# A change to a kernel

A Trainium2 kernel in Tile for eight cores. Each change is traced through the code before it is run; then its result is given, and at the end why.

## The inputs

From the reference program:

~~~python
kernel_name = 'mk_conv_preact_d2_conv_nhwc512_r2_6c1608'
~~~

The reference program's inputs, by name, type and shape, before any split over the cores:

~~~text
x: bfloat16 [8, 32, 32, 256]
L0_conv_qkv_w: bfloat16 [768, 256]
L0_conv_qkv_b: bfloat16 [768]
L0_conv_bias_table: bfloat16 [225, 16]
L1_conv_W: bfloat16 [256, 256]
L1_conv_b: bfloat16 [256]
~~~

## The kernel

This version passes the check below.

~~~python
import numpy as np
import ml_dtypes
from concourse import mybir
import concourse.bass as bass
from concourse.masks import make_identity
from concourse.replica_groups import get_cc_xor_peer_info
ALU = mybir.AluOpType
ACT = mybir.ActivationFunctionType
BF = mybir.dt.bfloat16
F32 = mybir.dt.float32
GROUP = [list(range(8))]
def input_shard_spec():
    return {"x": (None, "hbm", ("core_a", "core_b"), None)}
def _consts():
    sel = np.zeros((128, 128), np.float32)
    for j in range(64):
        for w in range(2):
            sel[(7 - j // 8) * 15 + 7 - j % 8, w * 64 + j] = 1.0
    gm = np.kron(np.eye(16), np.full((8, 8), 1.0 / 8192.0)).astype(np.float32)
    half = (np.arange(128) % 32 < 16).astype(np.float32)
    f = np.zeros((128, 132), np.float32)
    f[:, :128] = gm
    f[:, 128] = half
    f[:, 129] = 1.0 - half
    f[:, 130] = 1e-5
    mask = np.zeros((8, 128, 64), np.float32)
    for core in range(8):
        for w in range(2):
            wr, wc = 2 * (core % 2) + w, core // 2
            reg = np.zeros((8, 8))
            if wr == 3:
                reg[4:, :] += 2
            if wc == 3:
                reg[:, 4:] += 1
            reg = reg.reshape(64)
            mask[core, w * 64:(w + 1) * 64] = -100.0 * (reg[:, None] != reg[None, :])
    return sel.astype(ml_dtypes.bfloat16), f, mask.astype(ml_dtypes.bfloat16)
def kernel(tc, ins, outs):
    nc = tc.nc
    out = outs[0]
    x = ins["x"]
    qkv_w, qkv_b = ins["L0_conv_qkv_w"], ins["L0_conv_qkv_b"]
    btab, lw, lb = ins["L0_conv_bias_table"], ins["L1_conv_W"], ins["L1_conv_b"]
    sel_np, fc_np, mask_np = _consts()
    sel_d = nc.inline_tensor(sel_np, name="c_sel")
    fc_d = nc.inline_tensor(fc_np, name="c_f32")
    mask_d = nc.inline_tensor(mask_np, name="c_mask")
    units = [(t, 1) for t in range(8)]
    db = [nc.dram_tensor(f"db{u}", [n, 32, 32, 256], BF) for u, (_, n) in enumerate(units)]
    pid = nc.sync.partition_id()
    with (
        tc.sbuf_pool(name="const", bufs=1) as cp,
        tc.sbuf_pool(name="work", bufs=2) as wp,
        tc.psum_pool(name="spsum", bufs=1) as sp,
        tc.psum_pool(name="wpsum", bufs=1) as pp,
    ):
        nc.scalar.preload_act_table_set("natural_log_exp_and_others")
        xs = cp.tile([128, 8, 256], BF, name="xs")
        xr = x.rearrange("t r c d -> (r c) t d")
        nc.sync.dma_start(out=xs[:, 0:4, :], in_=xr[:, 0:4, :])
        nc.scalar.dma_start(out=xs[:, 4:8, :], in_=xr[:, 4:8, :])
        ones_t = cp.tile([128, 1], BF, name="ones_t")
        nc.gpsimd.memset(ones_t[:], 1.0)
        onesr = cp.tile([1, 128], BF, name="onesr")
        nc.gpsimd.memset(onesr[:], 1.0)
        ident = cp.tile([128, 128], BF, name="ident")
        make_identity(nc, ident[:])
        vx = [cp.tile([128, 2, 16, 17], BF, name=f"vx{i}") for i in range(2)]
        for v in vx:
            nc.gpsimd.memset(v[:, :, :, 16:17], 1.0)
        wraw = cp.tile([128, 6, 256], BF, name="wraw")
        nc.sync.dma_start(out=wraw[:], in_=qkv_w.rearrange("(a p) c -> p a c", p=128))
        fc = cp.tile([128, 132], F32, name="fc")
        nc.sync.dma_start(out=fc[:], in_=fc_d[:])
        sel = cp.tile([128, 128], BF, name="sel")
        nc.sync.dma_start(out=sel[:], in_=sel_d[:])
        mk = cp.tile([128, 64], BF, name="mk")
        nc.sync.dma_start(out=mk[:], in_=mask_d[bass.ds(pid, 1)].rearrange("a p f -> (a p) f"))
        qb = cp.tile([1, 256], BF, name="qb")
        nc.sync.dma_start(out=qb[:], in_=bass.AP(tensor=qkv_b[:].tensor, offset=0, ap=[[0, 1], [1, 256]]))
        vb = cp.tile([128, 256], BF, name="vb")
        lraw = cp.tile([128, 2, 256], BF, name="lraw")
        lbr = cp.tile([1, 256], BF, name="lbr")
        bg = cp.tile([113, 1024], BF, name="bg")
        gm, m_e, m_o, eps = fc[:, 0:128], fc[:, 128:129], fc[:, 129:130], fc[:, 130:131]
        xv = [cp.tile([128, 2, 256], BF, name=f"xv{p}") for p in range(4)]
        x1 = [cp.tile([128, 2, 256], BF, name=f"x1_{p}") for p in range(4)]
        xT = [cp.tile([128, 8, 128], BF, name=f"xT{h}") for h in range(2)]
        wT = [cp.tile([128, 768], BF, name=f"wT{h}") for h in range(2)]
        lT = cp.tile([128, 2, 256], BF, name="lT")
        bm = cp.tile([128, 4, 4, 64], BF, name="bm")
        rz = cp.tile([128, 8, 16], F32, name="rz")
        qs = cp.tile([128, 2], F32, name="qs")
        qp = cp.tile([1, 256], BF, name="qp")
        gat1 = cp.tile([128, 8, 32], F32, name="gat1")
        gat2 = [cp.tile([128, 8, 8 if p < 3 else 9], F32, name=f"gat2_{p}") for p in range(4)]
        gatf = cp.tile([128, 8, 32], F32, name="gatf")
        gath = cp.tile([128, 8, 2048], BF, name="gath")
        oall = cp.tile([128, 8, 256], BF, name="oall")
        onesf = cp.tile([128, 1], F32, name="onesf")
        nc.gpsimd.memset(onesf[:], 1.0)
        flag = cp.tile([1, 1], mybir.dt.int32, name="flag")
        st = {}
        place = {"q": "X", "av0": "X", "stat1": "X", "st2p": "Y", "av1": "Y", "qsp": "Y", "gs": "W", "v": 0, "fill": "Z", "h": "Z", "x1T": "Z", "ltp": "Z", "bsel0": "Y", "bsel1": "Z"}
        def bank(name, dt=F32, at=None):
            at = place.get(name, "W") if at is None else at
            shape = [128, 512 if dt == F32 else 1024]
            if isinstance(at, int):
                return sp.tile(shape, dt, name=f"{name}_{at}", offset=2048 * at)
            return pp.tile(shape, dt, name=name, tag=at)
        def gs_reduce(key, gat, n):
            s = wp.tile([128, n], F32, name=f"s{n}")
            st["red", key] = nc.vector.tensor_reduce(out=s[:], in_=gat[:].rearrange("p r f -> p f r"), axis=mybir.AxisListType.X, op=ALU.add)
            st["s", key] = s
        def gs_mm(key, n):
            ps = bank("gs", at={"g1": "Y", 2: 1}.get(key))
            nc.tensor.matmul(ps[:, 0:n], lhsT=gm, rhs=st["s", key][:, 0:n], start=True, stop=True)
            st["gs", key] = ps
        def gs_var(key, n):
            n2, ps = n // 2, st["gs", key]
            m = wp.tile([128, n2], F32, name=f"m{n}")
            nc.vector.tensor_copy(m[:], ps[:, 0:n2])
            v = wp.tile([128, n2], F32, name=f"v{n}")
            nc.vector.tensor_tensor(out=v[:], in0=m[:], in1=m[:], op=ALU.mult)
            nc.vector.tensor_tensor(out=v[:], in0=ps[:, n2:n], in1=v[:], op=ALU.subtract)
            st["mv", key] = (m, v)
        def gs_rstd(key, n):
            m, v = st["mv", key]
            r = wp.tile([128, n // 2], F32, name=f"r{n}")
            nc.scalar.activation(out=v[:], in_=v[:], func=ACT.Ln, bias=eps)
            nc.scalar.activation(out=r[:], in_=v[:], func=ACT.Exp, scale=-0.5)
            st["r", key] = r
        def gs_shift(key, n):
            m, _ = st["mv", key]
            b = wp.tile([128, n // 2], F32, name=f"b{n}")
            nc.vector.scalar_tensor_tensor(out=b[:], in0=m[:], scalar=-1.0, in1=st["r", key][:], op0=ALU.mult, op1=ALU.mult)
            st["b", key] = b
        with tc.collective(
            replica_groups=GROUP,
            shared_outs=[d[:] for d in db] + [gat1[:]] + [g[:] for g in gat2],
            sems=13,
        ) as cc, tc.manual_schedule():
            sq = [cp.tile([128, n, 256], BF, name=f"sq{k}") for k, n in enumerate((4, 2, 2))]
            nc.vector.tensor_tensor(out=sq[0][:], in0=xs[:, 0:4, :], in1=xs[:, 0:4, :], op=ALU.mult)
            nc.vector.tensor_tensor(out=sq[1][:], in0=xs[:, 4:6, :], in1=xs[:, 4:6, :], op=ALU.mult)
            nc.scalar.activation(out=sq[2][:], in_=xs[:, 6:8, :], func=ACT.Square)
            stat1_ps = bank("stat1")
            xTp = [sp.tile([128, 1024], BF, name=f"xTp{h}", offset=2048 * h) for h in range(2)]
            wTp = [sp.tile([128, 1024], BF, name=f"wTp{h}", offset=4096 + 2048 * h) for h in range(2)]
            def stat1(s, k, t0, n, off):
                for t in range(t0, t0 + n):
                    for hf in range(2):
                        col = k * 16 + hf * 8 + t
                        nc.tensor.matmul(stat1_ps[:, col:col + 1], lhsT=s[:, t - off, hf * 128:(hf + 1) * 128], rhs=ones_t[:], start=True, stop=True)
            def xtr(hf, ts):
                for t in ts:
                    nc.tensor.transpose(xTp[hf][:, t * 128:(t + 1) * 128], xs[:, t, hf * 128:(hf + 1) * 128], ident[:])
            stat1(xs, 0, 0, 4, 0)
            xtr(0, range(4))
            stat1(sq[0], 1, 0, 4, 0)
            stat1(xs, 0, 4, 4, 0)
            stat1(sq[1], 1, 4, 2, 4)
            stat1(sq[2], 1, 6, 2, 6)
            st1 = cp.tile([128, 32], F32, name="st1")
            nc.vector.tensor_copy(st1[:], stat1_ps[:, 0:32])
            inc = cc.remote_dma_broadcast_einops(gat1[:], st1[:], remote_sem=cc.sems[0], repeat="R p f -> S p R f")
            cc.wait_inc(cc.sems[0], inc, acquire=[gat1[:]])
            bsrc = btab[:, :].tensor
            for lo, n in ((0, 112), (112, 1)):
                nc.gpsimd.dma_start(
                    out=bg[lo:lo + n, :].rearrange("p (a b) -> p a b", a=8),
                    in_=bass.AP(tensor=bsrc, offset=lo * 16, ap=[[16, n], [240, 8], [1, 128]]))
            nc.gpsimd.tensor_copy(qp[:].rearrange("p (tt g e) -> p g tt e", tt=2, g=4), qb[:].rearrange("p (g tt e) -> p g tt e", tt=2, g=4))
            nc.gpsimd.dma_start(out=vb[:], in_=bass.AP(tensor=qkv_b[:].tensor, offset=512, ap=[[0, 128], [1, 256]]))
            nc.gpsimd.dma_start(out=lraw[:], in_=lw.rearrange("(a p) c -> p a c", p=128))
            nc.gpsimd.dma_start(out=lbr[:], in_=bass.AP(tensor=lb[:].tensor, offset=0, ap=[[0, 1], [1, 256]]))
            def fill(n, at=None):
                ps = bank("fill", at=at)
                for _ in range(n):
                    nc.tensor.matmul(ps[:], lhsT=ident[:], rhs=xs[:, 0:2, :].rearrange("p a b -> p (a b)"), start=True, stop=True)
            def wtr(hf):
                for a in range(6):
                    c0 = (a // 2) * 256
                    if a < 4:
                        dst = wTp[hf][:, c0:c0 + 256].rearrange("p (tt g e) -> p g tt e", tt=2, g=4)[:, 2 * (a % 2):2 * (a % 2) + 2]
                        idn = ident[:].rearrange("p (g tt e) -> p g tt e", g=2, tt=2)
                    else:
                        dst = wTp[hf][:, a * 128:(a + 1) * 128]
                        idn = ident[:]
                    nc.tensor.transpose(dst, wraw[:, a, hf * 128:(hf + 1) * 128], idn)
            xtr(0, range(4, 8))
            nc.scalar.copy(xT[0][:], xTp[0][:].rearrange("p (t k) -> p t k", t=8))
            xtr(1, range(8))
            wtr(0)
            gs_reduce("g1", gat1, 32)
            gs_mm("g1", 32)
            nc.vector.tensor_copy(xT[1][:], xTp[1][:].rearrange("p (t k) -> p t k", t=8))
            nc.scalar.copy(wT[0][:, 256:768], wTp[0][:, 256:768])
            wtr(1)
            gs_var("g1", 32)
            gs_rstd("g1", 32)
            for hf in range(2):
                nc.vector.tensor_scalar(out=wT[hf][:, 0:256], in0=wTp[hf][:, 0:256], scalar1=0.25, scalar2=None, op0=ALU.mult)
            nc.scalar.copy(wT[1][:, 256:768], wTp[1][:, 256:768])
            gs_shift("g1", 32)
            r1, b1 = st["r", "g1"], st["b", "g1"]
            fill(3)
            def xn_stage(p, engs):
                xn = cp.tile([128, 2, 256], BF, name=f"xn{p}")
                st[p, "xn"] = xn
                for k, (hf, im) in enumerate(((0, 0), (1, 0), (0, 1), (1, 1))):
                    c = hf * 8 + 2 * p + im
                    o, i = xn[:, hf, im * 128:(im + 1) * 128], xT[hf][:, 2 * p + im, :]
                    if engs[k] == "A":
                        nc.scalar.activation(out=o, in_=i, func=ACT.Identity, scale=r1[:, c:c + 1], bias=b1[:, c:c + 1])
                    else:
                        e = nc.gpsimd if engs[k] == "P" else nc.vector
                        e.tensor_scalar(out=o, in0=i, scalar1=r1[:, c:c + 1], scalar2=b1[:, c:c + 1], op0=ALU.mult, op1=ALU.add)
            def proj(p, names="kq"):
                xn = st[p, "xn"]
                for nm in names:
                    base = 256 if nm == "k" else 0
                    dst = bank(nm)
                    st[p, nm + "ps"] = dst
                    for tt in range(2):
                        for hf in range(2):
                            w = wT[hf][:, base + tt * 128:base + (tt + 1) * 128]
                            nc.tensor.matmul(dst[:, tt * 256:(tt + 1) * 256], lhsT=w, rhs=xn[:, hf, :], start=(hf == 0), stop=(hf == 1))
            def proj_v(p, at=None):
                xn = st[p, "xn"]
                psv = bank("v", at=at)
                st[p, "vps"] = psv
                for im in range(2):
                    for hf in range(2):
                        nc.tensor.matmul(psv[:, im * 256:(im + 1) * 256], lhsT=xn[:, hf, im * 128:(im + 1) * 128], rhs=wT[hf][:, 512:768], start=(hf == 0), stop=(hf == 1))
            def evac_k(p):
                keo = wp.tile([128, 2, 512], BF, name="keo")
                st[p, "keo"] = keo
                for eo, m in enumerate((m_e, m_o)):
                    nc.scalar.activation(out=keo[:, eo, :], in_=st[p, "kps"][:], func=ACT.Copy, scale=m)
            def evac_q(p):
                q = wp.tile([128, 2, 256], BF, name="q")
                st[p, "q"] = q
                nc.vector.tensor_tensor(out=q[:], in0=st[p, "qps"][:].rearrange("p (a b) -> p a b", a=2), in1=qs[:, :, None].to_broadcast([128, 2, 256]), op=ALU.add)
            def evac_v(p):
                o, i = vx[p % 2][:, :, :, 0:16], st[p, "vps"][:].rearrange("p (a h d) -> p a h d", a=2, h=16)
                if p == 0:
                    nc.scalar.copy(o, i)
                else:
                    nc.vector.tensor_copy(o, i)
            def xv_stage(p):
                nc.gpsimd.tensor_tensor(out=xv[p][:, 0, :], in0=xs[:, 2 * p, :], in1=vb[:], op=ALU.add)
                for w in range(2):
                    nc.gpsimd.tensor_tensor(out=xv[p][(1 - w) * 64:(2 - w) * 64, 1, :], in0=xs[w * 64:(w + 1) * 64, 2 * p + 1, :], in1=vb[w * 64:(w + 1) * 64, :], op=ALU.add)
            def scores(p):
                sb = sp.tile([128, 4, 2, 4, 64], F32, name="sb", offset=0)
                st[p, "sb"] = sb
                keo, q = st[p, "keo"], st[p, "q"]
                for c in range(4):
                    for g in range(4):
                        nc.tensor.matmul(
                            sb[c * 32:(c + 1) * 32, g].rearrange("p a b c -> p a (b c)"), lhsT=ident[g * 32:(g + 1) * 32, g * 32:(g + 1) * 32],
                            rhs=bm[g * 32:(g + 1) * 32, c].rearrange("p h i -> p (h i)")[:, None, :].to_broadcast([32, 2, 256]),
                            start=True, stop=False, skip_group_check=True)
                for im in range(2):
                    for tt in range(2):
                        for eo in range(2):
                            for w in range(2):
                                for g in range(4):
                                    o = tt * 256 + im * 128 + w * 64
                                    nc.tensor.matmul(
                                        sb[w * 64:(w + 1) * 64, g, im, tt * 2 + eo, :],
                                        lhsT=keo[g * 32:(g + 1) * 32, eo, o:o + 64],
                                        rhs=q[g * 32:(g + 1) * 32, tt, im * 128 + w * 64:im * 128 + w * 64 + 64],
                                        start=False, stop=True, skip_group_check=True)
            def expo(p, im):
                at = wp.tile([128, 4, 4, 64], BF, name=f"at{im}")
                st[p, "at", im] = at
                nc.scalar.activation(out=at[:], in_=st[p, "sb"][:, :, im], func=ACT.Exp)
            def av_mm(p):
                for w in range(2):
                    st[p, "av", w] = bank(f"av{w}")
                for h in range(16):
                    for im in range(2):
                        for w in range(2):
                            c = w ^ im
                            nc.tensor.matmul(
                                st[p, "av", w][c * 64:(c + 1) * 64, h * 17:h * 17 + 17],
                                lhsT=st[p, "at", im][w * 64:(w + 1) * 64, h // 4, h % 4, :],
                                rhs=vx[p % 2][w * 64:(w + 1) * 64, im, h, :],
                                start=True, stop=True)
            def norm(p, mid=lambda: None, late=lambda: None):
                ws = range(2)
                a3 = [st[p, "av", w][:, 0:272].rearrange("p (h d) -> p h d", h=16) for w in ws]
                y = [wp.tile([128, 256], BF, name=f"y{w}") for w in ws]
                for w in ws:
                    nc.vector.reciprocal(rz[:, 2 * p + w, :], a3[w][:, :, 16])
                mid()
                for w in ws:
                    nc.vector.tensor_tensor(out=y[w][:].rearrange("p (h d) -> p h d", h=16), in0=a3[w][:, :, 0:16], in1=rz[:, 2 * p + w, :, None].to_broadcast([128, 16, 16]), op=ALU.mult)
                late()
                for im in range(2):
                    for w in ws:
                        c = w ^ im
                        nc.vector.tensor_tensor(out=x1[p][w * 64:(w + 1) * 64, im, :], in0=y[w][c * 64:(c + 1) * 64, :], in1=xv[p][c * 64:(c + 1) * 64, im, :], op=ALU.add)
            def squares(p, eng):
                sq1 = wp.tile([128, 2, 256], BF, name="sq1")
                st[p, "sq1"] = sq1
                eng.tensor_tensor(out=sq1[:], in0=x1[p][:], in1=x1[p][:], op=ALU.mult)
            def stats2(p):
                ps = bank("st2p")
                for k, src in enumerate((x1[p], st[p, "sq1"])):
                    for im in range(2):
                        for hf in range(2):
                            c = k * 4 + hf * 2 + im
                            nc.tensor.matmul(ps[:, c:c + 1], lhsT=src[:, im, hf * 128:(hf + 1) * 128], rhs=ones_t[:], start=True, stop=True)
                st2 = wp.tile([128, 8 if p < 3 else 9], F32, name=f"st2_{p // 3}")
                if p == 3:
                    nc.tensor.matmul(ps[:, 8:9], lhsT=st["ok"][:], rhs=ones_t[:], start=True, stop=True)
                nc.vector.tensor_copy(st2[:], ps[:, 0:8 if p < 3 else 9])
                inc = cc.remote_dma_broadcast_einops(gat2[p][:], st2[:], remote_sem=cc.sems[1 + p], repeat="R p f -> S p R f")
                cc.wait_inc(cc.sems[1 + p], inc, acquire=[gat2[p][:]])
            def rows_ok():
                z = rz[:].rearrange("p t h -> p (t h)")
                ok = [wp.tile([128, 128], BF, name=f"ok{k}") for k in range(2)]
                st["ok"] = ok[0]
                nc.gpsimd.tensor_scalar(out=ok[0][:], in0=z, scalar1=1e20, scalar2=None, op0=ALU.is_le)
                nc.gpsimd.tensor_scalar(out=ok[1][:], in0=z, scalar1=1e-15, scalar2=None, op0=ALU.is_ge)
                nc.gpsimd.tensor_tensor(out=ok[0][:], in0=ok[0][:], in1=ok[1][:], op=ALU.mult)
            def set_flag():
                ps = bank("okp")
                nc.tensor.matmul(ps[0:1, 0:1], lhsT=st["s", 3][:, 8:9], rhs=onesf[:], start=True, stop=True)
                nc.vector.tensor_scalar(out=flag[:], in0=ps[0:1, 0:1], scalar1=131071.5, scalar2=None, op0=ALU.is_lt)
            def x1_tr(p, split=False):
                st[p, "x1n"] = wp.tile([128, 2, 2, 128], BF, name="x1n")
                one = None if split else bank("x1T", BF, at=0 if p == 2 else None)
                for im in range(2):
                    ps = bank("x1T", BF, at=(2, "Z")[im]) if split else one
                    st[p, "x1T", im] = ps
                    for hf in range(2):
                        j = hf * 2 + im
                        nc.tensor.transpose(ps[:, j * 128:(j + 1) * 128], x1[p][:, im, hf * 128:(hf + 1) * 128], ident[:])
            def x1_norm(p, im, engs):
                x1n, r2, b2, x1T = st[p, "x1n"], st["r", p], st["b", p], st[p, "x1T", im]
                for hf in range(2):
                    j = hf * 2 + im
                    o, i = x1n[:, im, hf, :], x1T[:, j * 128:(j + 1) * 128]
                    if engs[hf] == "A":
                        nc.scalar.activation(out=o, in_=i, func=ACT.Identity, scale=r2[:, j:j + 1], bias=b2[:, j:j + 1])
                    else:
                        nc.vector.tensor_scalar(out=o, in0=i, scalar1=r2[:, j:j + 1], scalar2=b2[:, j:j + 1], op0=ALU.mult, op1=ALU.add)
            def linear(p, im, split=False):
                if im == 0 or split:
                    st[p, "hps"] = bank("h", at="XY"[im] if split else {1: 3, 2: 1}.get(p))
                h = st[p, "hps"][:, im * 256:(im + 1) * 256]
                st[p, "h", im] = h
                nc.tensor.matmul(h, lhsT=onesr[:], rhs=lbr[:], start=True, stop=False)
                for hf in range(2):
                    nc.tensor.matmul(h, lhsT=st[p, "x1n"][:, im, hf, :], rhs=lT[:, hf, :], start=False, stop=(hf == 1))
            def send(unit, o):
                t0, n = units[unit]
                for arm in tc.SwitchCoreId(engines=[mybir.EngineType.Pool], n=128):
                    r = arm.logical % 8
                    pe = get_cc_xor_peer_info(arm.logical, r)
                    dst = db[unit][:, (r % 2) * 16:(r % 2) * 16 + 16, (r // 2) * 8:(r // 2) * 8 + 8, :].rearrange("n r c d -> r c n d")
                    cc.remote_dma(dst, o, remote_sem=cc.sems[5 + unit], pid=pe.peer_pid, routing_id=pe.peer_routing_id, dma_engine_mask=pe.peer_dma_mask)
                    if r == 0:
                        k = sum(bin(get_cc_xor_peer_info(arm.logical + k, k).peer_dma_mask).count("1") for k in range(8))
                        cc.wait_inc(cc.sems[5 + unit], k, acquire=[db[unit][:]])
            def store(t, skip=0):
                nc.sync.dma_start(
                    out=out[t].rearrange("h w c -> (h w c)").rearrange("(a b) -> a b", a=64),
                    in_=db[t][0].rearrange("h w c -> (h w c)").rearrange("(a b) -> a b", a=64), cond=(pid + skip == 0))
            def lif(p, im):
                t = 2 * p + im
                h = st[p, "h", im]
                u = wp.tile([128, 256], F32, name=f"u{im}")
                st["u", t] = u
                if t == 0:
                    nc.vector.tensor_copy(u[:], h)
                else:
                    nc.vector.scalar_tensor_tensor(out=u[:], in0=st["v"][:], scalar=0.5, in1=h, op0=ALU.mult, op1=ALU.add)
                if t < 7:
                    v = wp.tile([128, 256], F32, name="vs")
                    nc.vector.scalar_tensor_tensor(out=v[:], in0=u[:], scalar=2.0, in1=u[:], op0=ALU.is_lt, op1=ALU.mult)
                    st["v"] = v
            def spike(p, im, eng, dst=None):
                t = 2 * p + im
                u = st["u", t]
                if dst is not None:
                    nc.vector.scalar_tensor_tensor(out=dst, in0=u[:], scalar=2.0, in1=x1[p][:, im, :], op0=ALU.is_ge, op1=ALU.add)
                    return
                o = wp.tile([128, 256], BF, name=f"o{im}")
                if eng is nc.gpsimd:
                    spk = wp.tile([128, 256], BF, name="spk")
                    eng.tensor_scalar(out=spk[:], in0=u[:], scalar1=2.0, scalar2=None, op0=ALU.is_ge)
                    eng.tensor_tensor(out=o[:], in0=spk[:], in1=x1[p][:, im, :], op=ALU.add)
                else:
                    eng.scalar_tensor_tensor(out=o[:], in0=u[:], scalar=2.0, in1=x1[p][:, im, :], op0=ALU.is_ge, op1=ALU.add)
                send(t, o[:])
            xn_stage(0, "ADDD")
            proj(0, "k")
            ps = bank("qsp")
            for tt in range(2):
                nc.tensor.matmul(ps[:, tt:tt + 1], lhsT=qp[:, tt * 128:(tt + 1) * 128], rhs=onesr[:, 0:1], start=True, stop=True)
            nc.vector.tensor_scalar(out=qs[:], in0=ps[:, 0:2], scalar1=0.25, scalar2=None, op0=ALU.mult)
            proj(0, "q")
            evac_k(0)
            evac_q(0)
            for half in range(2):
                ps = bank(f"bsel{half}")
                for cc_ in range(2):
                    c = half * 2 + cc_
                    for k in range(2):
                        for g in range(4):
                            o = ps[g * 32:(g + 1) * 32, cc_ * 256:(cc_ + 1) * 256]
                            if k == 0:
                                nc.tensor.matmul(o, lhsT=sel[0:113, c * 32:(c + 1) * 32], rhs=bg[:].rearrange("p (i g h) -> p i g h", g=4, h=4)[:, :, g, :], start=True, stop=False, skip_group_check=True)
                            else:
                                nc.tensor.matmul(o, lhsT=ident[:, c * 32:(c + 1) * 32], rhs=mk[:, :, None].to_broadcast([128, 64, 4]), start=False, stop=True, skip_group_check=True)
                o, i = bm[:, half * 2:half * 2 + 2].rearrange("p c h i -> p c i h"), ps[:].rearrange("p (c i h) -> p c i h", c=2, h=4)
                if half == 0:
                    nc.scalar.copy(o, i)
                else:
                    nc.vector.tensor_copy(o, i)
            for p in range(1, 4):
                xn_stage(p, "PPPP")
                xv_stage(p - 1)
            xv_stage(3)
            proj_v(0, at="W")
            evac_v(0)
            for i in range(3):
                a, b = i - 1, i - 2
                scores(i)
                expo(i, 0)
                expo(i, 1)
                proj(i + 1, "k")
                evac_k(i + 1)
                proj(i + 1, "q")
                evac_q(i + 1)
                if i == 0:
                    ltp = bank("ltp", BF)
                    for hf in range(2):
                        for k in range(2):
                            nc.tensor.transpose(ltp[:, hf * 256 + k * 128:hf * 256 + (k + 1) * 128], lraw[:, k, hf * 128:(hf + 1) * 128], ident[:])
                    nc.vector.tensor_copy(lT[:], ltp[:, 0:512].rearrange("p (a b) -> p a b", a=2))
                if i < 2:
                    fill(2, "Y")
                if a >= 0:
                    stats2(a)
                if b >= 0:
                    linear(b, 0)
                    linear(b, 1)
                    lif(b, 0)
                    spike(b, 0, nc.gpsimd)
                proj_v(i + 1)
                av_mm(i)
                if a >= 0:
                    fill(1, 1)
                    gs_reduce(a, gat2[a], 8)
                    gs_mm(a, 8)
                    fill(2, 1)
                evac_v(i + 1)
                if b >= 0:
                    lif(b, 1)
                    spike(b, 1, nc.gpsimd)
                    store(0)
                    store(1)
                def mid():
                    gs_var(a, 8)
                    gs_rstd(a, 8)
                    x1_tr(a)
                def late():
                    gs_shift(a, 8)
                    if a == 0:
                        x1_norm(a, 0, "AA")
                if a >= 0:
                    norm(i, mid, late)
                else:
                    norm(i)
                squares(i, nc.vector)
                if a == 0:
                    x1_norm(a, 1, "DD")
            scores(3)
            expo(3, 0)
            expo(3, 1)
            fill(4, "W")
            stats2(2)
            x1_norm(1, 0, "DD")
            x1_norm(1, 1, "AA")
            linear(1, 0)
            lif(1, 0)
            fill(1, "W")
            av_mm(3)
            spike(1, 0, nc.vector)
            store(2)
            linear(1, 1)
            norm(3)
            rows_ok()
            gs_reduce(2, gat2[2], 8)
            squares(3, nc.vector)
            fill(3, "W")
            gs_mm(2, 8)
            stats2(3)
            x1_tr(2)
            x1_tr(3, split=True)
            gs_var(2, 8)
            gs_rstd(2, 8)
            lif(1, 1)
            gs_shift(2, 8)
            x1_norm(2, 0, "AA")
            x1_norm(2, 1, "AA")
            spike(1, 1, nc.vector)
            store(3)
            fill(2, "W")
            gs_reduce(3, gat2[3], 9)
            gs_mm(3, 8)
            gs_var(3, 8)
            gs_rstd(3, 8)
            linear(2, 0)
            linear(2, 1)
            lif(2, 0)
            gs_shift(3, 8)
            x1_norm(3, 0, "AA")
            linear(3, 0, split=True)
            x1_norm(3, 1, "DD")
            set_flag()
            spike(2, 0, nc.vector)
            linear(3, 1, split=True)
            lif(2, 1)
            spike(2, 1, nc.vector)
            lif(3, 0)
            spike(3, 0, nc.vector)
            lif(3, 1)
            spike(3, 1, nc.vector)
        redo = nc.values_load(flag[0:1, 0:1], min_val=0, max_val=1)
        with tc.If(redo > 0):
            with tc.collective(replica_groups=GROUP, shared_outs=[gatf[:], gath[:]], sems=2) as cc2:
                idf = cp.tile([128, 128], F32, name="idf")
                nc.vector.tensor_copy(idf[:], ident[:])
                def safe_exp(p, im):
                    at = wp.tile([128, 4, 4, 64], BF, name=f"at{im}")
                    st[p, "at", im] = at
                    for c in range(8):
                        g, k = c // 2, 2 * (c % 2)
                        sc = wp.tile([128, 128], F32, name="sc")
                        nc.vector.tensor_copy(sc[:].rearrange("p (h i) -> p h i", h=2), st[p, "sb"][:, g, im, k:k + 2, :])
                        ps = bank("scT")
                        nc.tensor.transpose(ps[:, 0:128], sc[:], idf[:])
                        pw = ps[:, 0:128].rearrange("p (w j) -> p w j", w=2)
                        mx = wp.tile([128, 2], F32, name="mx")
                        nc.vector.tensor_reduce(out=mx[:], in_=pw, axis=mybir.AxisListType.X, op=ALU.max)
                        d = wp.tile([128, 2, 64], F32, name="d")
                        nc.vector.tensor_tensor(out=d[:], in0=pw, in1=mx[:, :, None].to_broadcast([128, 2, 64]), op=ALU.subtract)
                        e = wp.tile([128, 128], BF, name="e")
                        nc.scalar.activation(out=e[:], in_=d[:].rearrange("p w j -> p (w j)"), func=ACT.Exp)
                        pb = bank("eT", BF)
                        nc.tensor.transpose(pb[:, 0:128], e[:], ident[:])
                        nc.vector.tensor_copy(at[:, g, k:k + 2, :], pb[:, 0:128].rearrange("p (h i) -> p h i", h=2))
                stf = cp.tile([128, 32], F32, name="stf")
                for p in range(4):
                    proj(p)
                    proj_v(p)
                    evac_k(p)
                    evac_q(p)
                    evac_v(p)
                    scores(p)
                    for im in range(2):
                        safe_exp(p, im)
                    av_mm(p)
                    norm(p)
                    squares(p, nc.vector)
                    ps = bank("stf")
                    for k, src in enumerate((x1[p], st[p, "sq1"])):
                        for im in range(2):
                            for hf in range(2):
                                c = k * 4 + hf * 2 + im
                                nc.tensor.matmul(ps[:, c:c + 1], lhsT=src[:, im, hf * 128:(hf + 1) * 128], rhs=ones_t[:], start=True, stop=True)
                    nc.vector.tensor_copy(stf[:].rearrange("p (k q j) -> p k q j", k=2, q=4)[:, :, p], ps[:, 0:8].rearrange("p (k j) -> p k j", k=2))
                inc = cc2.remote_dma_broadcast_einops(gatf[:], stf[:], remote_sem=cc2.sems[0], repeat="R p f -> S p R f")
                cc2.wait_inc(cc2.sems[0], inc, acquire=[gatf[:]])
                gs_reduce("f", gatf, 32)
                gs_mm("f", 32)
                gs_var("f", 32)
                gs_rstd("f", 32)
                gs_shift("f", 32)
                for p in range(4):
                    st["r", p] = st["r", "f"][:, p * 4:(p + 1) * 4]
                    st["b", p] = st["b", "f"][:, p * 4:(p + 1) * 4]
                    x1_tr(p)
                    for im in range(2):
                        x1_norm(p, im, "AA")
                    for im in range(2):
                        linear(p, im)
                    for im in range(2):
                        lif(p, im)
                        spike(p, im, nc.vector, dst=oall[:, 2 * p + im, :])
                inc = cc2.remote_dma_broadcast_einops(gath[:], oall[:].rearrange("p t c -> p (t c)"), remote_sem=cc2.sems[1], repeat="R p f -> S p R f")
                cc2.wait_inc(cc2.sems[1], inc, acquire=[gath[:]])
                for t in range(8):
                    for r in range(8):
                        nc.sync.dma_start(
                            out=out[t][(r % 2) * 16:(r % 2) * 16 + 16, (r // 2) * 8:(r // 2) * 8 + 8, :],
                            in_=gath[:, r, t * 256:(t + 1) * 256], cond=(pid == 0))
        for t in range(4, 8):
            store(t, redo)
~~~

## The check

Each version is built for the chip and then run in the instruction-level simulator with its race detector on. The run must end, and the outputs must be finite and agree with the reference within bounds. A version can fail by a data race, a semaphore race, a deadlock, NaN or inf, wrong values, a read of memory that it has not written, or a refusal by the build. The simulator fills memory that was never written with NaN and refuses most reads of bytes that still belong to an earlier tile. Tile gives a tile its slot at its first write; tiles of one tag take their slots in the order in which the code first writes them, while other ready work may be reordered; a deadlock over slots is found when the kernel is built.

## Change 1, to the kernel above

~~~diff
--- before.py
+++ after.py
@@ -328,7 +328,7 @@
                 nc.gpsimd.tensor_scalar(out=ok[1][:], in0=z, scalar1=1e-15, scalar2=None, op0=ALU.is_ge)
                 nc.gpsimd.tensor_tensor(out=ok[0][:], in0=ok[0][:], in1=ok[1][:], op=ALU.mult)
             def set_flag():
-                ps = bank("okp")
+                ps = bank("okp", at="Y")
                 nc.tensor.matmul(ps[0:1, 0:1], lhsT=st["s", 3][:, 8:9], rhs=onesf[:], start=True, stop=True)
                 nc.vector.tensor_scalar(out=flag[:], in0=ps[0:1, 0:1], scalar1=131071.5, scalar2=None, op0=ALU.is_lt)
             def x1_tr(p, split=False):
@@ -351,7 +351,7 @@
                         nc.vector.tensor_scalar(out=o, in0=i, scalar1=r2[:, j:j + 1], scalar2=b2[:, j:j + 1], op0=ALU.mult, op1=ALU.add)
             def linear(p, im, split=False):
                 if im == 0 or split:
-                    st[p, "hps"] = bank("h", at="XY"[im] if split else {1: 3, 2: 1}.get(p))
+                    st[p, "hps"] = bank("h", at={(2, 0): 1, (2, 1): 0, (3, 0): "X", (3, 1): "Y"}[p, im] if split else {1: 3, 2: 1}.get(p))
                 h = st[p, "hps"][:, im * 256:(im + 1) * 256]
                 st[p, "h", im] = h
                 nc.tensor.matmul(h, lhsT=onesr[:], rhs=lbr[:], start=True, stop=False)
@@ -515,16 +515,16 @@
             fill(2, "W")
             gs_reduce(3, gat2[3], 9)
             gs_mm(3, 8)
+            set_flag()
             gs_var(3, 8)
             gs_rstd(3, 8)
-            linear(2, 0)
-            linear(2, 1)
+            linear(2, 0, split=True)
+            linear(2, 1, split=True)
             lif(2, 0)
             gs_shift(3, 8)
             x1_norm(3, 0, "AA")
             linear(3, 0, split=True)
             x1_norm(3, 1, "DD")
-            set_flag()
             spike(2, 0, nc.vector)
             linear(3, 1, split=True)
             lif(2, 1)
~~~

### Trace

1. The hunks, in order.
   - Hunk 1: `set_flag` asks for `bank("okp", at="Y")`, so its PSUM tile moves from tag W to tag Y of `pp`.
   - Hunk 2: `linear` with `split` takes its bank from a dict: (2,0) bank 1, (2,1) bank 0, (3,0) X, (3,1) Y. Without split the old `.get(p)` stays.
   - Hunk 3: `set_flag()` moves to just after `gs_mm(3, 8)`. `linear(2, 0)` and `linear(2, 1)` become split calls. No semaphore, SBUF tile or DMA changes.

2. Can the dict lookup or `bank` fail? The split calls are (2,0), (2,1), (3,0) and (3,1), and all four keys exist. The dict sits inside the true arm of the conditional, so the unsplit calls never index it. Bank value 0 is not lost as falsy, since `bank` tests `at is None` and then `isinstance(at, int)`. The new tile is `h_0`, [128, 512] F32 at offset 0, 2048 bytes: one bank.

3. Do the split halves reach their readers? `linear(2, 0, split=True)` stores `h` as `h_1[:, 0:256]`. `linear(2, 1, split=True)` replaces `st[2, "hps"]` with `h_0`, and `h` is `h_0[:, 256:512]`. `lif` reads `st[p, "h", im]`, not `hps`, so the replacement loses nothing. In each bank the `onesr`/`lbr` matmul has `start=True` and two more matmuls follow without it. All three write the same 256 columns, so every value read was written.

4. Is bank 0 still in use when `h_0` is written? `scores(3)` puts `sb` over banks 0 to 3, and `expo(3, 0)` and `expo(3, 1)` read it. Then `x1_tr(2)` writes `x1T_0` at offset 0, [128, 1024] BF, the whole bank. Its readers are `x1_norm(2, 0, "AA")` and `x1_norm(2, 1, "AA")`, both before `linear(2, 1)` in the code. They run on ScalarE and the writer is TensorE. The offset-placed tiles already include overlapping ones (`xTp0`, `sb`, `x1T_0`), so `h_0` is one more tracked tile whose first write waits for `x1T_0` to be released. Those norms also produce the `x1n` halves that `linear` consumes. `linear(2, 1)` directly reads the im=1 half written by the last reader of `x1T_0`, so the data dependency orders it as well. No overwrite.

5. Bank 1: `gs_mm(2, 8)` writes `gs_1`; `gs_var(2, 8)` reads it on VectorE well before `linear(2, 0)`. The name `h_1` was already used for p=2. `x1_tr(3, split=True)` uses bank 2 and Z, and `linear(1, ...)` uses bank 3, so neither meets banks 0 or 1.

6. Y, in first-write order near the end: `av1` of p=3, `st2p` of `stats2(3)`, `okp`, then `h` of (3,1). `norm(3)` reads `av1` before `stats2(3)`. `st2p` is released by `nc.vector.tensor_copy(st2[:], ...)`, which precedes the new `set_flag` on VectorE. `okp` is released by the `tensor_scalar` writing `flag`, before `linear(3, 1, split=True)` needs Y. X for (3,0) is as before, last held by `av0` and read by `norm(3)`.

7. Could the earlier `set_flag` close a cycle? On TensorE the order is `gs_mm(3)`, the `okp` matmul, `linear(2, 0)`. The `okp` matmul needs `st["s", 3][:, 8:9]`, written by `gs_reduce(3, gat2[3], 9)`, the same tile `gs_mm(3)` has just needed, plus the Y slot from step 6. On VectorE the flag operation waits for that matmul, then `gs_var(3)` follows. Neither TensorE instruction waits for anything later on VectorE: `gs_3` in W waits only for the earlier `fill(2, "W")`. `linear(2, ...)` waits for ScalarE norms whose inputs come from `gs_shift(2, 8)`, already earlier. No cycle closes.

8. Is the flag's value altered? Column 8 of `s9` is complete after the reduction over ranks, and `onesf` is set by memset at the start. The matmul is fp32 into PSUM, and the int32 `flag` is written once and read after the collective. `gs_mm(3, 8)` uses only columns 0 to 7.

9. Engine collisions: `lif(2, 0)` reads bank 1 while TensorE may write bank 0. The Trainium skill states that collisions are per bank and quadrant, so the split removes sharing. `okp` in Y no longer shares W with `gs_3`, which `gs_var(3)` reads.

10. In the redo branch, `linear(p, im)` is unsplit and keeps bank 1 for p=2. `scores` there writes `sb` over bank 0 after `lif(2, 1)` has read `h_0`, a tracked release.

11. Every suspicion closes. The riskiest new access is the `h_0` write over `x1T_0`; it is closed by `x1_norm(2, 1, "AA")`, the last reader of that bank and the producer of the operand `linear(2, 1)` reads. The forecast is a pass.

Verdict before the run: it passes the check (chance of passing: 93 in 100).

### Result

The version passed the check.

## Why change 1 passed

A near version deadlocked:

~~~text
concourse.bass_interp.DeadlockException: Deadlock detected!
Tile okp_1888 (needed by I-1889, InstMatmult from kernel.py::332) is waiting for a slot of tag 'W' of pool 'wpsum' (bufs=1); all of that tag's slots are held by gs_1886.
If the tiles on a line above must be live at the same time, raise bufs= for their tag or give some of them another tag.
Core 0, ins I-1890, InstTensorScalarPtr from kernel.py::333 deadlocked waiting for instruction I-1889, InstMatmult from kernel.py::332 to complete in instruction I-1890
Core 0, ins I-1892, InstTensorCopy from kernel.py::122 deadlocked waiting for instruction I-1890, InstTensorScalarPtr from kernel.py::333 to start in instruction I-1892
[cut]
~~~

From that version to this one:

~~~diff
--- before.py
+++ after.py
@@ -329,5 +329,5 @@
                 nc.gpsimd.tensor_tensor(out=ok[0][:], in0=ok[0][:], in1=ok[1][:], op=ALU.mult)
             def set_flag():
-                ps = bank("okp")
+                ps = bank("okp", at="Y")
                 nc.tensor.matmul(ps[0:1, 0:1], lhsT=st["s", 3][:, 8:9], rhs=onesf[:], start=True, stop=True)
                 nc.vector.tensor_scalar(out=flag[:], in0=ps[0:1, 0:1], scalar1=131071.5, scalar2=None, op0=ALU.is_lt)
~~~

The place most easily broken is the early `set_flag()`. It now stands between `gs_mm(3, 8)` and `gs_var(3, 8)`, while the `gs` tile of key 3 is still unread in tag W, which has one slot in `wpsum` (`bufs=1`). Its first reader, `nc.vector.tensor_copy(m[:], ps[:, 0:n2])` in `gs_var`, comes after the flag's `tensor_scalar` on VectorE.

With `bank("okp")` the tile defaults to W, and the cycle closes. The okp matmul (I-1889) waits for the slot held by `gs_1886`. The flag operation (I-1890) waits for that matmul. The `tensor_copy` (I-1892), which reads that slot's holder, waits for I-1890 to start. That is the near version's message, and the differing line is only `at="Y"`.

In tag Y the okp tile needs `st2p` of `stats2(3)` released. Its reader `nc.vector.tensor_copy(st2[:], ...)` stands earlier on VectorE, before `gs_reduce(3, ...)`. So nothing okp waits for lies behind it. The later Y tile, `h` of (3,1), waits only for the flag's read.

In the original kernel okp could stay in W because `set_flag()` followed `gs_var(3, 8)`. The rule, a slot shared by tag and, for the `gs` tile here, freed by its last reader, is from the message and the code.

On a chip. No chip run of this version is shown, and a pass in the simulator leaves that open.

The trace in hindsight. The forecast was right. Steps 6 and 7 decided it: step 6 found the Y slot free, and step 7 tested the earlier `set_flag` for a cycle. Step 7 did not spell out that W would have deadlocked; step 9 mentions W only as sharing with `gs_3`, a collision matter, whereas the near run shows a slot deadlock.

False in step 7: "`gs_3` in W waits only for the earlier `fill(2, "W")`". `bank("gs", at=...)` for key 3 yields a tile named `gs`, not `gs_3`; that name appears in step 9 too. Its wait on the fill is right.

False in step 4: the data dependency does not order the first write of `h_0` as well. That write is the matmul of `onesr` and `lbr`, which reads no `x1n`; only the tracked release of `x1T_0` holds it back.

The pass settles the doubts on the banks 0 and 1 halves in the simulator; the redo branch of step 10 is not shown as run.

To carry over. Under `tc.manual_schedule()`, when an instruction pair is moved between a PSUM tile's writer and its last reader, check that the moved tile's tag is not the one-slot tag that tile still holds, or, if it is, that the holder's last reader does not wait, by data or by its place on its engine, for the moved pair or for work behind it.
